# A change to a kernel

A Trainium2 kernel in raw Bass. Each change is traced through the code before it is run; then its result is given, and at the end why.

## The inputs

From the reference program:

~~~python
kernel_name = 'mk_rec_standalone_d1_rec_r8_f9ca40'
~~~

The reference program's inputs, by name, type and shape:

~~~text
r_user_idx: int32 [512]
r_context_idx: int32 [512, 3]
L0_rec_edge_index: int32 [2, 200000]
L0_rec_user_emb: float32 [12500, 32]
L0_rec_service_emb: float32 [6250, 32]
L0_rec_W1: float32 [32, 32]
L0_rec_b1: float32 [32]
L0_rec_W2: float32 [32, 32]
L0_rec_b2: float32 [32]
L0_rec_fc_W: float32 [128, 6250]
L0_rec_fc_b: float32 [6250]
~~~

## The kernel

This version passes the check below. Parts that the changes do not touch are left out, as marked.

~~~python
import concourse.bass as bass
from concourse import mybir
from contextlib import ExitStack
F32 = mybir.dt.float32
F16 = mybir.dt.float16
BF16 = mybir.dt.bfloat16
FP8 = mybir.dt.float8e4
I32 = mybir.dt.int32
I16 = mybir.dt.int16
U8 = mybir.dt.uint8
U16 = mybir.dt.uint16
U32 = mybir.dt.uint32
ALU = mybir.AluOpType
ACT = mybir.ActivationFunctionType
AX = mybir.AxisListType
P = 128
D = 32
D3 = 3 * D
N = 6250
NH = -(-N // P)
# ... lines 21 to 26 left out
USED = EC + 1
JH = -(-USED // P)
T = JH * P
# ... lines 30 to 33 left out
BANK = 512
PLO = 7
LEVELS = 15
SUBC = 1 << (LEVELS - PLO)
NS = -(-T // SUBC)
NQ2 = -(-NS * NH // P)
FRONT = 2 * BANK
LAST_ROWS = NS * NH - (NQ2 - 1) * P
# ... lines 42 to 47 stand in the diff
WIDE = USED + P
SHORT = 12
assert NS == 7 and NQ2 == 3 and T - MAIN == P and USED - MAIN <= 1 << SHORT - PLO
# ... lines 51 to 53 left out
MULT = 2
# ... lines 55 to 57 left out
BCOL = 130
NBATCH = USED // BCOL
BUFS = 3
BMAX = USED - (NBATCH - 1) * BCOL
# ... lines 62 to 68 stand in the diff
BANKS = 6
SLOTS = 3
RING = 2 * GC
PACE = (-22, -16, -10, -4)
EARLY_WORDS, WORDS_BY = 92, 102
# ... lines 74 to 80 stand in the diff
FC_PART = 1568
ONE8 = (0x42400000, 0x42E00000)
UNIT = 2.0 ** -9
# ... lines 84 to 95 left out
def sort_plan():
    plan, domain = [], "T"
    for level in range(1, LEVELS + 1):
        for bit in range(level - 1, -1, -1):
# ... lines 100 to 103 left out
            plan.append(("stage", level, bit, bit == level - 1 and level > 1, d))
    return plan
def batch_cols(n):
    return n * BCOL, (n + 1) * BCOL if n < NBATCH - 1 else USED
# ... lines 108 to 118 stand in the diff
def scale_of(g):
    return 2.0 ** (86 - (first_chunk(g) >> 23 - K_DCH))
def tiles_of(g):
    return NH * chunks_of(g)
def bytes_of(g):
    return -(-tiles_of(g) // 2) * 2 * P
def pairs_of(g):
    return -(-tiles_of(g) // PAIR)
# ... lines 127 to 135 stand in the diff
               W1, b1, W2, b2, fc_W, fc_b, out):
    table = nc.dram_tensor("context_table", (NP, D), F32).ap()
# ... lines 138 to 143 stand in the diff
    NQ = len(CHUNKS)
    NCH = [(c, min(BANK, N - c)) for c in range(0, N, BANK)]
    ZC = [(c, min(16, NH - c)) for c in range(0, NH, 16)]
    ctx = ExitStack()
    with ctx:
        def sem(name):
            return ctx.enter_context(nc.semaphore(name))
        def sb(name, shape, dt):
            return ctx.enter_context(nc.sbuf_tensor(name, shape, dt))
        diff = sb("diff", [P, P], F32)
        ident = sb("ident", [P, P], F32)
# ... lines 155 to 159 left out
        above = sb("above", [P, NH], F32)
        minus_one = sb("minus_one", [P, NH], F32)
        to_low = sb("to_low", [P, 2, P], F32)
        of_runs = sb("of_runs", [P, NS, 2 * NS], F32)
# ... lines 164 to 166 left out
        run_of = sb("run_of", [P, NQ2], F32)
# ... lines 168 to 178 left out
        base = sb("base", [P, NQ2], F32)
# ... lines 180 to 188 left out
        zero_row = sb("zero_row", [1, BANK], BF16)
        W1b = sb("W1b", [P, P], F32)
        W2b = sb("W2b", [P, P], F32)
        bias = sb("bias", [P, 2, D], F32)
# ... lines 193 to 199 stand in the diff
        count_T = sb("count_T", [P, NQ2, NH], F32)
        window = sb("window", [P, NQ2, NH], I32)
        flags = sb("flags", [P, 3], F32)
        bad = sb("bad", [1, 1], I32)
        worst = sb("worst", [1, 1], F32)
        y_s = sb("y_s", [P, 2, GC * D3], F32)
# ... lines 206 to 240 left out
        gath = at(o, RING * NQ2 * P * 4, F32).rearrange("p (k q t) -> p k q t", k=RING, q=NQ2)
# ... lines 242 to 249 left out
        X0 = at(X0_AT, NH * D * 4, F32).rearrange("p (h f) -> p h f", f=D)
        assert PARTS0 + 2 * PART_B <= X0_AT
        TB = T * 4
        SAME0 = adj_at[2]
        same = at(SAME0, JH * (P - MULT) * 4, F32).rearrange("p (j t) -> p j t", t=P - MULT)
        follow = at(SAME0 + TB, JH * MULT * 4, F32).rearrange("p (j k) -> p j k", k=MULT)
        same2 = at(SAME0 + TB + JH * MULT * 4, JH * MULT * 4, F32).rearrange("p (j k) -> p j k", k=MULT)
        KEYS0 = -(-(SAME0 + TB + 2 * JH * MULT * 4) // 64) * 64
        keys = [at(KEYS0 + k * TB, TB, F32) for k in range(2)]
# ... lines 259 to 266 left out
        block_diff = at(o, NS * NH * 4, F32).rearrange("p (s c) -> p s c", c=NH)
        o += NS * NH * 4
        row_sum = at(o, 2 * NS * NH * 4, F32)[0:NH, :].rearrange("p (a r) -> p a r", a=2)
# ... lines 270 to 278 left out
        before_row = []
# ... lines 280 to 282 left out
        to_block = at(o, (BLOCK0 + P + NH - 1) * 4, F32)
# ... lines 284 to 319 left out
        pp = [ctx.enter_context(nc.psum_tensor(f"pp{k}", [P, 2 * BANK], F32)) for k in range(3)]
        psY = ctx.enter_context(nc.psum_tensor("psY", [P, BANK], F32))
        psX = ctx.enter_context(nc.psum_tensor("psX", [P, BANK], F32))
# ... lines 323 to 326 left out
        ident_set, floats_set, bits_set = map(sem, ("ident_set", "floats_set", "bits_set"))
        dst_in, src_in, nodes_in, weights_in, heads_in, fc_in = map(sem, ("dst_in", "src_in", "nodes_in", "weights_in", "heads_in", "fc_in"))
        edges_set, consts, chain, sorted_to, front_sorted, turned, moved = map(sem, ("edges_set", "consts", "chain", "sorted_to", "front_sorted", "turned", "moved"))
        codes_set, places_set, pads_zero, words_ready, steps_ready, batch_used = map(sem, ("codes_set", "places_set", "pads_zero", "words_ready", "steps_ready", "batch_used"))
        counted, sums_set, glue_in, glue_out, root_in, root_out, dis_ready, windows = map(sem, ("counted", "sums_set", "glue_in", "glue_out", "root_in", "root_out", "dis_ready", "windows"))
        rest_ready, part_out, clamped, users_in = map(sem, ("rest_ready", "part_out", "clamped", "users_in"))
        ordered_out, follow_in, flags_set, flags_sum, bad_set = map(sem, ("ordered_out", "follow_in", "flags_set", "flags_sum", "bad_set"))
# ... lines 334 to 339 stand in the diff
        spilled = [sem(f"spilled{k}") for k in range(SLOTS)]
        loaded = [sem(f"loaded{k}") for k in range(5)]
        y2_done, y2_read, table_ready = map(sem, ("y2_done", "y2_read", "table_ready"))
        table_out = [sem(f"table_out{k}") for k in range(4)]
        rows_in = [sem(f"rows_in{b}") for b in range(BB)]
        feat_T, feat_copied, fc_mm, fc_read = map(sem, ("feat_T", "feat_copied", "fc_mm", "fc_read"))
        stored = [sem(f"stored{k}") for k in range(4)]
        g_edges, g_set, g_parted, g_x_ready, g_table, g_staged, g_stage_free = map(sem, ("g_edges", "g_set", "g_parted", "g_x_ready", "g_table", "g_staged", "g_stage_free"))
# ... lines 348 to 356 stand in the diff
                else:
                    on_turn(step, n % 2, stages, turns)
                    turns += 1
            return stages, turns
        skip = lambda *a: None
        STAGES, TURNS = walk(skip, skip)
        sorted_rows = keys[len(PLAN) % 2]
# ... lines 364 to 369 stand in the diff
        walk(skip, lambda step, cur, stages, turns: PIECES.append(PIECES[-1] + len(pieces_of(step[1]))))
        halves_of = lambda level, left: left == "T" or level == LEVELS or 1 << level - PLO < P
        SHORT_DONE = SHORT * (SHORT + 1) // 2
        LAST_TURN, DONE_TURN = TURNS - 1, TURNS - 2
# ... lines 374 to 395 left out
        for k in range(DONE_TURN + 1):
            n = max(-(-units_by(TURN_STAGES[k], k + 1) // UNITS), -(-words_by(TURN_STAGES[k], k) // WORDS)) - 1
            assert n < BUFS or tiles_by[k] >= batch_cols(n - BUFS)[1], (k, n)
        def dis_w(c, w):
# ... lines 400 to 406 stand in the diff
        def adj_tile(slot, n):
            return adj8[slot][:, n // 2, :, n % 2]
        def write_out(eng, mine):
            out_v = out.rearrange("(p b) n -> p b n", b=BB)
            for n in range(mine, BB * len(OUT_W), 2):
                b, j = divmod(n, len(OUT_W))
                eng.wait_ge(fc_read, b * len(NCH) + sum(1 for c, w in NCH if c < OUT_AT[j] + OUT_W[j]))
# ... lines 414 to 416 left out
        def _(sp):
            for row, tile, landed in ((1, dst_i, dst_in), (0, src_i, src_in)):
                sp.dma_start(tile[0:P // 2, 0:MAIN], edge_index[row, 0:MAIN * P // 2].rearrange("(p t) -> p t", t=MAIN)).then_inc(landed, 16)
                if row:
                    sp.wait_ge(edges_set, 1)
                sp.dma_start(tile[0:SIDE, USED:WIDE], edge_index[row, MAIN * P:EC * P].rearrange("(p t) -> p t", t=P)).then_inc(landed, 16)
# ... lines 423 to 425 left out
            sp.dma_start(X0[:, 0:FULL, :], service_emb[0:FULL * P, :].rearrange("(h l) f -> l h f", l=P)).then_inc(nodes_in, 16)
            sp.dma_start(X0[0:TAIL, FULL, :], service_emb[FULL * P:N, :]).then_inc(nodes_in, 16)
# ... lines 428 to 431 left out
            sp.dma_start(bias[:, 0, :], b1[None, :].to_broadcast((P, D))).then_inc(weights_in, 16)
            sp.dma_start(bias[:, 1, :], b2[None, :].to_broadcast((P, D))).then_inc(weights_in, 16)
            sp.dma_start(uidx[:], user_idx.rearrange("(p b) -> p b", p=P)).then_inc(heads_in, 16)
            sp.dma_start(cidx[:], context_idx.rearrange("(p b) c -> p b c", p=P)).then_inc(heads_in, 16)
            sp.wait_ge(gap_set, 1)
# ... lines 437 to 449 stand in the diff
                sp.dma_start(follow[:, j, :], runs).then_inc(follow_in, 16)
            sp.wait_ge(flags_set, 2)
            sp.dma_start(flag_table, flags[:]).then_inc(flags_sum, 16)
            sp.wait_ge(flags_sum, 16)
            sp.dma_start(flag_row, flag_table.rearrange("(o p) k -> o (p k)", o=1)).then_inc(flags_sum, 16)
            for g in range(NSPILL):
                for k in range(SPILL_PARTS):
                    a, b = (pairs_of(g) * n // SPILL_PARTS for n in (k, k + 1))
                    c, e = (min(n * PAIR // 2 * 2 * P, bytes_of(g)) for n in (a, b))
                    sp.wait_ge(evicted, pairs_before(g) + b)
                    sp.dma_start(spill[g, :, c:e], at(adj_at[g % SLOTS] + c, e - c, U8)).then_inc(spilled[g % SLOTS], 16)
            for k in range(SLOTS):
                sp.wait_ge(spilled[k], 16 * SPILL_PARTS * len(range(k, NSPILL, SLOTS)))
# ... lines 463 to 470 left out
            with sp.If(is_bad == 0):
                sp.wait_ge(filled, pairs_before(NG))
                for i in range(3, NG):
                    if i >= 5:
                        sp.wait_ge(y2_done, i - 4)
                    part = -(-bytes_of(ORDER[i]) // LOAD_PARTS)
# ... lines 477 to 498 left out
        def _(pool):
# ... lines 500 to 519 left out
            ins.then_inc(runs_set, 1)
            pool.wait_ge(runs_set, 2)
            pool.wait_ge(sorted_to, 2)
# ... lines 523 to 525 left out
            iota(octal[:], [[0, NH * GC], [1, 8]], 0, 0).then_inc(octal_set, 1)
            pool.wait_ge(clamped, 1)
            for b in range(BB):
                nc.gpsimd.indirect_dma_start(feat[:, b, 0:D], None, user_emb,
                    bass.IndirectOffsetOnAxis(ap=ucl[:, b:b + 1], axis=0)).then_inc(users_in, 16)
            pool.wait_ge(octal_set, 1)
            pool.wait_ge(batch_used, NBATCH)
# ... lines 533 to 552 stand in the diff
                pool.wait_ge(x_done, NG)
                iota(g_hi_wide, [[1, NH], [0, D]], 0, 0).then_inc(g_wide, 1)
                for layer in range(2):
                    pool.wait_ge(g_table, 16 * (layer + 1))
                    with pool.Fori(0, TURNS_G) as i:
                        pool.wait_ge(g_staged, i + (1 + layer * TURNS_G))
                        for j in range(U):
                            pool.wait_ge(g_slot_free, i * U + (j + 1 + layer * GT))
                            pool.sem_inc(g_turn, 1)
                            nc.gpsimd.indirect_dma_start(g_rows[j], None, messages,
                                bass.IndirectOffsetOnAxis(ap=g_stage[:, j:j + 1], axis=0)).then_inc(g_rows_in[j], 16)
            for k in range(4):
                pool.wait_ge(table_out[k], 16 * len(range(k, NG, 4)))
# ... lines 566 to 570 left out
        def _(act):
# ... lines 572 to 604 left out
            def on_turn(step, cur, stages, turns):
                steps(words_by(stages, turns))
                dst = keys[1 - cur]
                _, level, left = step
                half = 1 << max(level + 1 - PLO - 1, 0)
                h = 1 << (level - 1 - PLO if left == "T" else PLO - 1)
                for q, c, w in pieces_of(level):
                    act.wait_ge(turned, PIECES[turns] + q + 1)
# ... lines 613 to 623 left out
                if turns == DONE_TURN:
                    act.wait_ge(counted, 1)
                    nc.scalar.copy(sums_s[:, 0:BANK], psY[:, :])
# ... lines 627 to 641 stand in the diff
                k, used = ring_at(g, dd)
                act.wait_ge(gat[k], 16 * NQ2 * (used + 1))
                for q in range(NQ2):
                    tile = gath[0:rows_of(q), k, q, :]
                    ins = nc.scalar.activation(tile, tile, ACT.Identity, bias=neg_low[0:rows_of(q), q, d:d + 1], scale=scale_of(g))
                ins.then_inc(clipped, 1)
            def set_y(g):
# ... lines 649 to 652 left out
                nc.scalar.copy(y_s[:, g % 2, 0:w], psY[:, 0:w]).then_inc(y_set, 1)
            def copy_x(g):
# ... lines 655 to 658 left out
                nc.scalar.copy(x_T[0:w, :], psT[0:w, :]).then_inc(x_copied, 1)
# ... lines 660 to 662 left out
            for g in range(NG):
                if g >= SLOTS:
                    act.wait_ge(spilled[g % SLOTS], 16 * SPILL_PARTS * (g // SLOTS))
                    act.wait_ge(y_done, g - SLOTS + 1)
                if g == 2:
                    act.wait_ge(flags_set, 2)
                for k in range(pairs_of(g)):
                    gp = pairs_before(g) + k
                    n0, n1 = k * PAIR, min((k + 1) * PAIR, tiles_of(g))
# ... lines 672 to 683 stand in the diff
            is_bad = nc.scalar.value_load(bad[:], min_val=0, max_val=1)
            def write_table(i, g):
# ... lines 686 to 702 left out
        def _(dve):
            n_chain = [0]
            def link(ins):
                n_chain[0] += 1
                ins.then_inc(chain, 1)
                dve.wait_ge(chain, n_chain[0])
# ... lines 709 to 722 left out
            def block_constants():
# ... lines 724 to 733 left out
                V.tensor_tensor(run_ge[:], row_of[:].rearrange("p (q o) -> p q o", o=1).to_broadcast((P, NQ2, NS - 1)),
                                run_ends[:].rearrange("p (o k) -> p o k", o=1).to_broadcast((P, NQ2, NS - 1)), ALU.is_ge)
                link(V.tensor_scalar(dch_i[:], dch_i[:], K_DCH, None, ALU.logical_shift_left))
                V.tensor_scalar(dch_i[:], dch_i[:], GUARD, None, ALU.bitwise_or)
# ... lines 738 to 749 stand in the diff
                    V.tensor_scalar(same_bf[:, q, :], block_row[:, 0:NH], block_of[:, q:q + 1], None, ALU.is_equal)
                    V.tensor_scalar(before_row[q][:, 0:NS * NH - q * P], block_row[:, q * P:NS * NH], block_of[:, q:q + 1], None, ALU.is_equal)
                link(V.tensor_scalar(block_i[:], block_of[:], float(1 << K_BLK), None, ALU.mult))
# ... lines 753 to 759 left out
                V.tensor_tensor(low_key[:], low_key[:], unit_key[:].rearrange("p (o c) -> p o c", o=1).to_broadcast((P, NQ2, NH)), ALU.subtract).then_inc(low_set, 1)
# ... lines 761 to 768 left out
            def codes(side, node, up):
                step, way_up = half_c[:, 0:USED], one_s[:, 0:USED]
# ... lines 771 to 805 left out
            def exchange(o_low, o_high, low, high, turned_sign, low_sign=None):
                if low_sign is not None:
                    V.scalar_tensor_tensor(out=o_low, in0=low, scalar=low_sign, in1=high, op0=ALU.mult, op1=ALU.min)
                    return V.scalar_tensor_tensor(out=o_high, in0=low, scalar=low_sign, in1=high, op0=ALU.mult, op1=ALU.max)
                if turned_sign:
                    V.scalar_tensor_tensor(out=o_low, in0=high, scalar=-1.0, in1=low, op0=ALU.mult, op1=ALU.min)
                    return V.scalar_tensor_tensor(out=o_high, in0=high, scalar=-1.0, in1=low, op0=ALU.mult, op1=ALU.max)
                V.tensor_tensor(o_low, low, high, ALU.min)
                return V.tensor_tensor(o_high, low, high, ALU.max)
# ... lines 815 to 824 left out
            def glue(part):
                if part == 0:
                    dve.wait_ge(glue_out, 1)
                    V.tensor_copy(column_diff, psX[:, 0:HIGH - 2]).then_inc(glue_in, 1)
                elif part == 1:
                    dve.wait_ge(glue_out, 2)
                    V.tensor_copy(block_diff.rearrange("p s c -> p (s c)"), psY[:, 0:NS * NH]).then_inc(glue_in, 1)
                elif part == 2:
                    dve.wait_ge(glue_out, 3)
                    link(V.tensor_scalar(deg[:], psX[:, 128:128 + NH], 1.0, None, ALU.add))
                    V.reciprocal(tmp49[:], deg[:]).then_inc(root_in, 1)
# ... lines 836 to 863 stand in the diff
                h = 1 << (bit if domain == "T" else bit - PLO)
                neg = mirror and domain == "J"
# ... lines 866 to 876 left out
                if to_turn or from_turn:
                    if from_turn:
                        dve.wait_ge(moved, PIECES[turns - 1] + FRONT // BANK)
                    direct = from_turn and halves_of(level, "J" if domain == "T" else "T")
# ... lines 881 to 885 left out
                    if from_turn:
                        dve.wait_ge(moved, PIECES[turns])
# ... lines 888 to 894 left out
                ins.then_inc(sorted_to, 1)
            def on_turn(step, cur, stages, turns):
                histogram(units_by(stages, turns + 1))
                if turns == HIST_END + 1:
# ... lines 899 to 912 stand in the diff
            def flag_rows():
                link(V.tensor_tensor(same, rows[:, :, MULT:P], rows[:, :, 0:P - MULT], ALU.is_equal))
                V.scalar_tensor_tensor(out=same, in0=rows[:, :, MULT:P], scalar=pad, in1=same, op0=ALU.is_lt, op1=ALU.mult,
                                       accum_out=flags[:, 1:2]).then_inc(flags_set, 1)
            def flag_ends():
                dve.wait_ge(follow_in, 16 * JH)
# ... lines 919 to 928 stand in the diff
                dve.wait_ge(clipped, fetched_before(g + 1))
                if g >= 2:
                    dve.wait_ge(picked, fetched_before(g - 1))
                V.tensor_scalar(mk16[:, k0:k0 + w, :, :].rearrange("p k q t -> p (k q t)"), gath[:, k0:k0 + w, :, :].rearrange("p k q t -> p (k q t)"),
                                0.0, 32768.0, ALU.max, ALU.min).then_inc(masked, 1)
            def group_fields(g):
# ... lines 935 to 938 left out
                V.tensor_copy(code.bitcast(F32)[:, 0:nt], psX[:, 0:nt]).then_inc(fields, 1)
# ... lines 940 to 960 left out
            def one_hots(g, h):
                ha, nt = first_half(g), tiles_of(g)
                a, b = (0, ha) if h == 0 else (ha, nt)
                if h == 0:
                    dve.wait_ge(made1, g + 1)
                if g:
                    dve.wait_ge(filled, pairs_before(g - 1) + first_half(g - 1) // PAIR if h == 0 else pairs_before(g))
                n = b - a
                V.tensor_tensor(src32[h][:, 0:n * 32].rearrange("p (n v w) -> p n v w", w=8, v=4),
                                octets[:, a:b, :].rearrange("p n (o w) -> p n o w", o=1).to_broadcast((P, n, 4, 8)),
                                quads[:, :, a:b].rearrange("p v (n o) -> p n v o", o=1).to_broadcast((P, n, 4, 8)), ALU.mult)
                for i in range(8):
                    ins = V.tensor_scalar(dst32[h][:, i, :, 0:n], bit32[:, :, a:b].bitcast(I32), abs(6 - i), TWOS,
                                          ALU.logical_shift_left if i <= 6 else ALU.arith_shift_right, ALU.bitwise_and)
                ins.then_inc(hot_ready, 1)
# ... lines 976 to 995 left out
            def post_split(g):
                dve.wait_ge(z_done, g + 1)
                split_z(g, link, xs[:, g % 2, 0:chunks_of(g), :]).then_inc(x_done, 1)
            def set_bad():
                dve.wait_ge(flags_sum, 32)
                link(V.tensor_reduce(worst[:], flag_row, axis=AX.X, op=ALU.max))
                V.tensor_scalar(bad[:], worst[:], 0.0, None, ALU.is_gt).then_inc(bad_set, 1)
            group_masks(0)
# ... lines 1004 to 1023 stand in the diff
                    flag_ends()
                post_sum(g)
# ... lines 1026 to 1029 left out
            def to_table(i, g, x, joined):
                w = chunks_of(g)
                joined(V.tensor_tensor(x, x, dis_w(first_chunk(g), w), ALU.mult))
                V.tensor_tensor(x, x, bias[:, 1:2, :].to_broadcast((P, w, D)), ALU.add).then_inc(table_ready, 1)
# ... lines 1034 to 1117 left out
        def _(pe):
            MM = nc.tensor.matmul
# ... lines 1120 to 1123 left out
            for r in range(4):
                mine = range(4 * r, min(4 * r + 4, NW))
# ... lines 1126 to 1159 left out
            def on_turn(step, cur, stages, turns):
                src = keys[cur]
# ... lines 1162 to 1173 left out
                if turns == DONE_TURN:
                    count_tiles(USED)
                    MM(psY[:, :], zero_row[0:1, 0:P], zero_row[0:1, :], start=False, stop=True)
                    MM(pp[2][:, 0:BANK], zero_row[0:1, 0:P], zero_row[0:1, :], start=False, stop=True).then_inc(counted, 1)
# ... lines 1178 to 1180 left out
                    ins.then_inc(glue_out, 1)
                    for s in range(NS):
                        ins = MM(psY[:, NH * s:NH * (s + 1)], sums_s[:, ROWS * s:ROWS * (s + 1)], next_block[:], start=True, stop=True)
                    ins.then_inc(glue_out, 1)
                    pe.wait_ge(glue_in, 1)
                    halves = column_diff.rearrange("p (c k) -> p k c", k=2)
# ... lines 1187 to 1215 stand in the diff
                pe.wait_ge(masked, g + 1)
                if dd == 0 and g:
                    pe.wait_ge(fields, g)
                if dd == 0 and g > 2:
                    pe.wait_ge(x_done, g - 2)
                o = psX[:, 0:NH * c].rearrange("p (b c) -> p b c", c=c)[:, :, dd]
                for q in range(NQ2):
                    ins = MM(o, mkb[0:rows_of(q), k, q, :], same_bf[0:rows_of(q), q, :], start=(q == 0), stop=(q == NQ2 - 1))
                ins.then_inc(picked, 1)
            def pair(g, k):
# ... lines 1226 to 1236 left out
                ins.then_inc(filled, 1)
            def stationary(layer, b):
                return parts[layer][:, b, :, :].rearrange("p k f -> p (k f)")
# ... lines 1240 to 1245 stand in the diff
                    spread(psY, 0, g % SLOTS, n, c)
            def spread(tile, layer, slot, n, c):
                b, dd = divmod(n, c)
# ... lines 1249 to 1255 left out
            def turn_x(g):
# ... lines 1257 to 1260 left out
                nc.tensor.transpose(psT[0:w, :], xs[:, g % 2, 0:chunks_of(g), :].rearrange("p h f -> p (h f)"), ident[:]).then_inc(x_turned, 1)
            def linear_x(g):
                w = chunks_of(g) * D
                pe.wait_ge(x_copied, g + 1)
# ... lines 1265 to 1271 stand in the diff
                for k in range(pairs_of(g)):
                    pair(g, k)
                    if k < LAG:
                        if g:
                            aggregate(*late[k])
                            if k == LAG - 1:
                                own_rows(psY, 0, g - 1).then_inc(y_done, 1)
                    elif k > LAG:
# ... lines 1280 to 1286 stand in the diff
                        turn_x(g - 1)
                    if g and k == turns_x(g)[2]:
                        linear_x(g - 1)
            g = NG - 1
            for k in range(pairs_of(g) - LAG, pairs_of(g)):
                aggregate(g, k)
            own_rows(psY, 0, g).then_inc(y_done, 1)
# ... lines 1294 to 1374 left out
~~~

## The check

Each version is built for the chip and then run in the instruction-level simulator with its race detector on. The run must end, and the outputs must be finite and agree with the reference within bounds. A version can fail by a data race, a semaphore race, a deadlock, NaN or inf, wrong values, a read of memory that it has not written, or a refusal by the build. The simulator fills memory that was never written with NaN and refuses most reads of bytes that still belong to an earlier tile.

## Change 1, to the kernel above

~~~diff
--- before.py
+++ after.py
@@ -42,6 +42,7 @@
 GAP = P
 SPAN = SUBC * P + GAP
 LAST_SPAN = (T - (NS - 1) * SUBC) * P + GAP
+LOW_SPAN = P * P + GAP
 BLOCK0 = P - 1
 MAIN = USED // P * P
 SIDE = EC - MAIN
@@ -62,7 +63,9 @@
 UNITS = 8
 WORDS = HW
 GC = 4
-SIZES = [1, 2, 2] + [GC] * 11
+SIZES = [2, 2, GC, 1] + [GC] * 10
+FIRSTS = [0, 2, 4, 48] + [8 + GC * k for k in range(10)]
+EARLY_GROUPS, EARLY = 2, 4
 NG = len(SIZES)
 NW = -(-NH // GC)
 PAIR = 8
@@ -74,7 +77,14 @@
 COUNTED_LATE = 66
 W1_FROM, W1_EVERY = 14, 6
 EARLY_UNITS, EARLY_BY = 2 * UNITS, 20
-FIRST_PACE = {3: (1, 3, 5, 7), 4: (9, 13, 17, 21)}
+RAMP = 4
+RAMP_RELATIVES = {
+    0: {5: [(2, 0)], 10: [(2, 1)]},
+    1: {1: [(2, 2)], 5: [(2, 3)], 10: [(3, 0)]},
+    2: {2: [(4, 0)], 7: [(4, 1)], 12: [(4, 2)], 17: [(4, 3)]},
+    3: {},
+    4: {1: [(5, 0)], 4: [(5, 1)], 7: [(5, 2)], 10: [(5, 3)], 14: [(6, 0)], 17: [(6, 1)], 20: [(6, 2)], 23: [(6, 3)]},
+}
 LAG = 3
 SPILL_PARTS = 4
 LOAD_PARTS = 4
@@ -108,11 +118,11 @@
 def chunks_of(g):
     return SIZES[g]
 def first_chunk(g):
-    return sum(SIZES[1:g]) if g else sum(SIZES[1:])
+    return FIRSTS[g]
 def fetched_before(g):
     return sum(SIZES[:g])
 def group_of(b):
-    return next((g for g in range(1, NG) if b < first_chunk(g) + SIZES[g]), 0)
+    return next(g for g in range(NG) if first_chunk(g) <= b < first_chunk(g) + SIZES[g])
 def ring_at(g, dd):
     n = (g % 2) * GC + GC - chunks_of(g) + dd
     return n, len([k for k in range(g % 2, g, 2) if dd >= chunks_of(g) - chunks_of(k)])
@@ -127,9 +137,13 @@
 def first_half(g):
     return tiles_of(g) // 2 // PAIR * PAIR
 def turns_x(g):
-    return (16, 17, 19) if SIZES[g] == GC else (10, 11, 12)
-def relative_at(g):
-    return ((4, 5), (3, 5, 7, 9), (3, 5, 7, 9))[g] if g < 3 else (5, 8, 11, 14)
+    return {GC: (16, 17, 19), 2: (10, 11, 12), 1: (4, 5, 6)}[SIZES[g]]
+def relatives_at(g, k):
+    if g in RAMP_RELATIVES:
+        return RAMP_RELATIVES[g].get(k, ())
+    return [(g + 2, dd) for dd in range(GC) if k == (5, 8, 11, 14)[dd] and g + 2 < NG]
+def pick_at(g):
+    return {0: 6, 1: 7, 2: 12, 3: 3, 4: 12}.get(g, 2)
 def pairs_before(g):
     return sum(pairs_of(k) for k in range(g))
 def gcn_kernel(nc, user_idx, context_idx, edge_index, user_emb, service_emb,
@@ -138,6 +152,7 @@
     spill = nc.dram_tensor("adjacency_spill", (NG, P, SLOT_BYTES), U8).ap()
     messages = nc.dram_tensor("message_table", (NP, D), F32).ap()
     ordered = nc.dram_tensor("ordered_keys", ((NS - 1) * SPAN + LAST_SPAN, 1), F32).ap()
+    ordered_low = nc.dram_tensor("ordered_low_halves", (NS * LOW_SPAN, 1), F32).ap()
     flag_table = nc.dram_tensor("flag_table", (P, 3), F32).ap()
     PLAN = sort_plan()
     CHUNKS = [(c, min(BANK, T - c)) for c in range(0, T, BANK)]
@@ -193,7 +208,10 @@
         deg = sb("deg", [P, NH], F32)
         dis = sb("dis", [P, NH], F32)
         tmp49 = sb("tmp49", [P, NH], F32)
-        once = sb("once", [P, NH], F32)
+        once = sb("once", [P, NH + NQ2 * EARLY], F32)
+        low_base = sb("low_base", [P, NQ2], F32)
+        low_f = sb("low_f", [P, NQ2, EARLY], F32)
+        low_window = sb("low_window", [P, NQ2, EARLY], I32)
         step49 = sb("step49", [P, NH], F32)
         next_less = sb("next_less", [P, HIGH - 2], F32)
         next_block = sb("next_block", [P, NH], F32)
@@ -334,6 +352,8 @@
         gat = [sem(f"gat{k}") for k in range(RING)]
         low_set = sem("low_set")
         gap_set, gap_out, runs_set, gath_clear = map(sem, ("gap_set", "gap_out", "runs_set", "gath_clear"))
+        half_to, half_front, half_turned, half_moved = ([sem(f"{name}_{half}") for half in ("low", "high")] for name in ("half_to", "half_front", "half_turned", "half_moved"))
+        low_out = sem("low_out")
         clipped, masked, picked, fields, made1, hot_ready = map(sem, ("clipped", "masked", "picked", "fields", "made1", "hot_ready"))
         filled, evicted, y_done, y_set, x_set, x_turned, x_copied, z_done, x_done = map(sem, ("filled", "evicted", "y_done", "y_set", "x_set", "x_turned", "x_copied", "z_done", "x_done"))
         blocks_zero, octal_set, w1_turned, w1_copied, w1_done, w1_set = map(sem, ("blocks_zero", "octal_set", "w1_turned", "w1_copied", "w1_done", "w1_set"))
@@ -348,9 +368,9 @@
         g_slot_free, g_spread_ready, g_mm, g_summed, g_x_set, g_turned, g_added, g_turn, g_wide = map(sem, ("g_slot_free", "g_spread_ready", "g_mm", "g_summed", "g_x_set", "g_turned", "g_added", "g_turn", "g_wide"))
         g_copied, g_z, g_chain = map(sem, ("g_copied", "g_z", "g_chain"))
         g_rows_in = [sem(f"g_rows_in{k}") for k in range(U)]
-        def walk(on_stage, on_turn):
+        def walk(on_stage, on_turn, plan=PLAN):
             stages = turns = 0
-            for n, step in enumerate(PLAN):
+            for n, step in enumerate(plan):
                 if step[0] == "stage":
                     on_stage(step, n % 2, stages, turns)
                     stages += 1
@@ -364,6 +384,13 @@
         rows = sorted_rows.rearrange("p (j t) -> p j t", t=P)
         TURN_STAGES = []
         walk(skip, lambda step, cur, stages, turns: TURN_STAGES.append(stages))
+        HALF_J, HALF_T = PLAN[-2 * PLO - 1:-PLO - 1], PLAN[-PLO:]
+        HEAD = PLAN[:-2 * PLO - 1]
+        assert PLAN[-PLO - 1][0] == "turn" and all(e[0] == "stage" for e in HALF_J + HALF_T) and HALF_J[0][2] == LEVELS - 2
+        HEAD_STAGES, _ = walk(skip, skip, HEAD)
+        HALF_TURN = len(HEAD) + PLO
+        HALF_PIECES = ((0, BANK // P), (BANK // P, MAIN // (2 * P)))
+        half_of = lambda tile, half: tile[:, 0:MAIN].rearrange("p (s two c) -> p s two c", two=2, c=P)[:, :, half, :]
         cols_of = lambda level: T if level <= SHORT else MAIN
         pieces_of = lambda level: [(q, c, w) for q, (c, w) in enumerate(CHUNKS) if c < cols_of(level)]
         PIECES = [0]
@@ -400,7 +427,7 @@
             return dis[:, c:c + w].rearrange("p (h o) -> p h o", o=1).to_broadcast((P, w, D))
         subset_at = lambda s, a, b: ordered[s * SPAN + a:s * SPAN + b, :]
         rows_of = lambda q: P if q < NQ2 - 1 else LAST_ROWS
-        ORDER = list(range(NG - SLOTS, NG)) + list(range(NG - SLOTS - 1, -1, -1))
+        ORDER = list(range(NG - SLOTS, NG)) + sorted(range(NG - SLOTS), key=lambda g: (-SIZES[g], -g))
         KEPT = [g % SLOTS for g in ORDER[:SLOTS]] + [3, 4]
         place2 = [KEPT[i % 5] for i in range(NG)]
         NSPILL = NG - 3
@@ -437,13 +464,18 @@
             whole = ordered[0:(NS - 1) * SPAN, :].rearrange("(s e) o -> s (e o)", e=SPAN)
             sp.dma_start(whole[:, SUBC * P:SPAN], y_s[0:NS - 1, 0, 0:GAP]).then_inc(gap_out, 16)
             sp.dma_start(subset_at(NS - 1, LAST_SPAN - GAP, LAST_SPAN).rearrange("(s e) o -> s (e o)", e=GAP), y_s[0:1, 0, 0:GAP]).then_inc(gap_out, 16)
-            sp.wait_ge(sorted_to, STAGES + 1)
+            low_rows = ordered_low.rearrange("(s e) o -> s (e o)", e=LOW_SPAN)
+            sp.dma_start(low_rows[:, P * P:LOW_SPAN], y_s[0:NS, 0, 0:GAP]).then_inc(gap_out, 16)
+            sp.wait_ge(half_to[0], 2 * PLO)
+            for a, b in ((0, 4), (4, NS)):
+                sp.dma_start(low_rows[a:b, 0:P * P].rearrange("s (q t) -> q s t", t=P), rows[:, 2 * a:2 * b - 1:2, :]).then_inc(low_out, 16)
+            sp.wait_ge(half_to[1], 2 * PLO)
             for s in range(NS):
                 w = min(SUBC, T - s * SUBC)
                 sp.dma_start(subset_at(s, 0, w * P).rearrange("(j q t) o -> q j (t o)", q=P, t=P),
                              rows[:, s * SUBC // P:(s * SUBC + w) // P, :]).then_inc(ordered_out, 16)
             sp.wait_ge(ordered_out, 16 * NS)
-            sp.wait_ge(gap_out, 32)
+            sp.wait_ge(gap_out, 48)
             for j in range(JH):
                 s, c = divmod(j * P, SUBC)
                 runs = subset_at(s, (c + 1) * P, (c + 1) * P + P * P).rearrange("(q t) o -> q (t o)", t=P)[:, 0:MULT]
@@ -533,20 +565,23 @@
             nc.gpsimd.memset(gath[LOW:P, :, NQ2 - 1, :], 0.0).then_inc(gath_clear, 1)
             pool.wait_ge(gath_clear, 1)
             pool.wait_ge(windows, 1)
-            pool.wait_ge(gap_out, 32)
-            pool.wait_ge(ordered_out, 16 * NS)
+            pool.wait_ge(gap_out, 48)
+            pool.wait_ge(low_out, 32)
             for g in range(NG):
+                if g == EARLY_GROUPS:
+                    pool.wait_ge(ordered_out, 16 * NS)
                 for dd in range(chunks_of(g)):
                     d = first_chunk(g) + dd
                     k, _ = ring_at(g, dd)
                     if g >= 2 and dd == 0:
                         pool.wait_ge(masked, g - 1)
-                    if g >= 3:
-                        pool.wait_ge(filled, FIRST_PACE[g][dd] if g in FIRST_PACE else pairs_before(g - 2) + PACE[dd])
+                    if g > RAMP:
+                        pool.wait_ge(filled, pairs_before(g - 2) + PACE[dd])
+                    table_of, places = (ordered_low, low_window) if g < EARLY_GROUPS else (ordered, window)
                     for q in range(NQ2):
                         n = rows_of(q)
-                        nc.gpsimd.indirect_dma_start(gath[0:n, k, q, :], None, ordered,
-                            bass.IndirectOffsetOnAxis(ap=window[0:n, q, d:d + 1], axis=0)).then_inc(gat[k], 16)
+                        nc.gpsimd.indirect_dma_start(gath[0:n, k, q, :], None, table_of,
+                            bass.IndirectOffsetOnAxis(ap=places[0:n, q, d:d + 1], axis=0)).then_inc(gat[k], 16)
             pool.wait_ge(bad_set, 1)
             is_bad = nc.gpsimd.value_load(bad[:], min_val=0, max_val=1)
             with pool.If(is_bad == 1):
@@ -627,15 +662,25 @@
                     nc.scalar.copy(sums_s[:, BANK:NS * ROWS], pp[2][:, 0:NS * ROWS - BANK]).then_inc(sums_set, 1)
                     act.wait_ge(root_in, 1)
                     nc.scalar.activation(dis[:], tmp49[:], ACT.Sqrt).then_inc(root_out, 1)
-            walk(skip, on_turn)
-            for k in range(3):
+            walk(skip, on_turn, HEAD)
+            def copy_half(half):
+                dst = keys[1 - HALF_TURN % 2]
+                for piece, (a, b) in enumerate(HALF_PIECES):
+                    act.wait_ge(half_turned[half], piece + 1)
+                    nc.scalar.copy(half_of(dst, half)[:, a:b, P // 2:P],
+                                   pp[half][:, a * P:b * P].rearrange("p (s c) -> p s c", c=P)[:, :, P // 2:P]).then_inc(half_moved[half], 1)
+            def cast_part(k):
                 act.wait_ge(rest_ready, k + 1)
                 nc.scalar.copy(parts[0][:, :, k, :], X0).then_inc(part_out, 1)
+            copy_half(0)
+            cast_part(0)
             act.wait_ge(low_set, 1)
             for g in range(NG):
                 d, w = first_chunk(g), chunks_of(g)
                 ins = nc.scalar.mul(neg_low[:, :, d:d + w], low_key[:, :, d:d + w], -scale_of(g))
             ins.then_inc(low_set, 1)
+            copy_half(1)
+            cast_part(1)
             act.wait_ge(low_set, 2)
             def relative(g, dd):
                 d = first_chunk(g) + dd
@@ -672,12 +717,14 @@
                     m0, m1 = n0 // 2, -(-n1 // 2)
                     act.wait_ge(filled, gp + 1)
                     nc.scalar.copy(adj16[g % SLOTS][:, m0 * P:m1 * P], bank(gp)[:, 0:(m1 - m0) * P]).then_inc(evicted, 1)
+                    if g == 0 and k == 1:
+                        cast_part(2)
                     if g and k == LAG - 1:
                         set_y(g - 1)
                     if g and k == turns_x(g)[1]:
                         copy_x(g - 1)
-                    if g + 2 < NG and k in relative_at(g):
-                        relative(g + 2, relative_at(g).index(k))
+                    for at_g, dd in relatives_at(g, k):
+                        relative(at_g, dd)
             set_y(NG - 1)
             copy_x(NG - 1)
             act.wait_ge(bad_set, 1)
@@ -738,12 +785,15 @@
                 V.tensor_scalar(wide_i[:], step_i[:], 1.0, 54.0, ALU.mult, ALU.add)
                 V.tensor_tensor(next_less[:], ident[:, 0:HIGH - 2], next_less[:], ALU.subtract)
                 V.memset(flags[:], 0.0)
+                V.memset(once[:], 0.0)
+                V.memset(low_f[:], 0.0)
                 V.tensor_tensor(row_f[:, 0:1], row_i[:, 0:1], row_i[:, 1:2], ALU.add)
                 link(V.tensor_reduce(run_of[:], run_ge[:], axis=AX.X, op=ALU.add))
                 V.tensor_scalar(unit_key[:].bitcast(I32), wide_i[:], 23, None, ALU.logical_shift_left)
                 V.tensor_tensor(next_block[:], next_less[:, 0::2], next_less[:, 1::2], ALU.add)
                 V.tensor_scalar(row_f[:, 0:1], row_f[:, 0:1], -1.0, 15.5, ALU.mult, ALU.add)
                 V.tensor_scalar(base[:], run_of[:], float(SPAN), None, ALU.mult)
+                V.tensor_scalar(low_base[:], run_of[:], float(LOW_SPAN), None, ALU.mult)
                 link(V.scalar_tensor_tensor(out=block_of[:], in0=run_of[:], scalar=-float(NH), in1=row_of[:], op0=ALU.mult, op1=ALU.add))
                 V.tensor_scalar(row_f[:, 0:1], row_f[:, 0:1], sign[:, 5:6], 15.5, ALU.mult, ALU.add)
                 for q in range(NQ2):
@@ -836,28 +886,30 @@
                 elif part == 3:
                     dve.wait_ge(glue_out, 4)
                     V.tensor_copy(count_T[:], psY[:, 0:64 * NQ2].rearrange("p (q c) -> p q c", c=64)[:, :, 0:NH])
-                    V.tensor_scalar(once[:], psY[:, 256:256 + NH], float(P), None, ALU.is_gt)
-                    link(V.tensor_copy(row_sum.rearrange("p a (s c) -> p (a s) c", c=NH),
-                                       psY[0:NH, 192:192 + 2 * NS].rearrange("p (s o) -> p s o", o=1).to_broadcast((NH, 2 * NS, NH))))
-                    V.tensor_reduce(flags[:, 0:1], once[:], axis=AX.X, op=ALU.max).then_inc(glue_in, 1)
+                    V.tensor_copy(row_sum.rearrange("p a (s c) -> p (a s) c", c=NH),
+                                  psY[0:NH, 192:192 + 2 * NS].rearrange("p (s o) -> p s o", o=1).to_broadcast((NH, 2 * NS, NH))).then_inc(glue_in, 1)
                 elif part == 4:
-                    dve.wait_ge(glue_out, 5)
-                    for rows_in_q, q0, q1 in ((P, 0, NQ2 - 1), (LAST_ROWS, NQ2 - 1, NQ2)):
-                        ins = V.tensor_tensor(window[0:rows_in_q, q0:q1, :],
-                                              psX[0:rows_in_q, 64 * q0:64 * q1].rearrange("p (q c) -> p q c", c=64)[:, :, 0:NH],
-                                              base[0:rows_in_q, q0:q1].rearrange("p (q o) -> p q o", o=1).to_broadcast((rows_in_q, q1 - q0, NH)), ALU.add)
-                    ins.then_inc(windows, 1)
+                    dve.wait_ge(glue_out, 6)
+                    for n, q0, q1 in ((P, 0, NQ2 - 1), (LAST_ROWS, NQ2 - 1, NQ2)):
+                        starts = psX[0:n, 64 * q0:64 * q1].rearrange("p (q c) -> p q c", c=64)
+                        spread_base = lambda tile, w: tile[0:n, q0:q1].rearrange("p (q o) -> p q o", o=1).to_broadcast((n, q1 - q0, w))
+                        V.tensor_tensor(low_f[0:n, q0:q1, :], starts[:, :, 0:EARLY], spread_base(low_base, EARLY), ALU.add)
+                        V.tensor_scalar(once[0:n, NH + q0 * EARLY:NH + q1 * EARLY].rearrange("p (q c) -> p q c", c=EARLY),
+                                        starts[:, :, 0:EARLY], float(P * P - 2 * P), None, ALU.is_gt)
+                        ins = V.tensor_tensor(window[0:n, q0:q1, :], starts[:, :, 0:NH], spread_base(base, NH), ALU.add)
+                    link(ins)
+                    V.tensor_scalar(low_window[:], low_f[:], 0.0, None, ALU.max).then_inc(windows, 1)
+                elif part == 5:
+                    link(V.tensor_scalar(once[:, 0:NH], psX[:, 256:256 + NH], float(P), None, ALU.is_gt))
+                    V.tensor_reduce(flags[:, 0:1], once[:], axis=AX.X, op=ALU.max)
             def newton():
                 dve.wait_ge(root_out, 1)
                 link(V.tensor_tensor(step49[:], dis[:], dis[:], ALU.mult))
                 link(V.tensor_tensor(step49[:], step49[:], deg[:], ALU.mult))
                 link(V.tensor_scalar(step49[:], step49[:], -0.5, 1.5, ALU.mult, ALU.add))
                 V.tensor_tensor(dis[:], dis[:], step49[:], ALU.mult).then_inc(dis_ready, 1)
-            GLUE_AT = {TURN_STAGES[DONE_TURN] + d: part for part, d in enumerate((5, 6, 7, 11, 14))}
             def on_stage(step, cur, stages, turns):
                 histogram(units_by(stages, turns))
-                if stages in GLUE_AT:
-                    glue(GLUE_AT[stages])
                 _, level, bit, mirror, domain = step
                 s, t = keys[cur], keys[1 - cur]
                 dve.wait_ge(sorted_to, stages + 1)
@@ -899,14 +951,40 @@
                     dve.wait_ge(weights_in, 16 * (2 * GC + 2))
                     V.tensor_scalar(W2b[:], W2b[:], 1 / UNIT, None, ALU.mult)
                     clamp_indices()
-                if turns == LAST_TURN:
-                    dve.wait_ge(batch_used, NBATCH)
-                    V.memset(follow, 0.0)
-                    dve.wait_ge(w1_set, 4)
-                    newton()
-                    dve.wait_ge(dis_ready, 1)
-                    V.scalar_tensor_tensor(out=X0, in0=X0, scalar=1 / UNIT, in1=dis_w(0, NH), op0=ALU.mult, op1=ALU.mult).then_inc(rest_ready, 1)
-            walk(on_stage, on_turn)
+            walk(on_stage, on_turn, HEAD)
+            def half_stage(half, k, a, b, direct=False):
+                step = (HALF_J + HALF_T)[k]
+                n = len(HEAD) + k + (1 if k >= PLO else 0)
+                s, t = keys[n % 2], keys[1 - n % 2]
+                h = 1 << (step[2] if step[4] == "T" else step[2] - PLO)
+                side = lambda tile, which: half_of(tile, half)[:, a:b, :].rearrange("p s (m two h) -> p s m two h", two=2, h=h)[:, :, :, which, :]
+                low = pp[half][:, a * P:b * P].rearrange("p (s m two h) -> p s m two h", s=b - a, two=2, h=h)[:, :, :, 0, :] if direct else side(s, 0)
+                return exchange(side(t, 0), side(t, 1), low, side(s, 1), False)
+            def half_columns(half, glue_at):
+                for k in range(PLO):
+                    if k in glue_at:
+                        glue(glue_at[k])
+                    if k == 0:
+                        dve.wait_ge(sorted_to, HEAD_STAGES + 1)
+                    else:
+                        dve.wait_ge(half_to[half], k)
+                    if k < PLO - 1:
+                        half_stage(half, k, 0, HALF_PIECES[-1][1]).then_inc(half_to[half], 1)
+                    else:
+                        half_stage(half, k, *HALF_PIECES[0]).then_inc(half_front[half], 1)
+                        half_stage(half, k, *HALF_PIECES[1]).then_inc(half_to[half], 1)
+            def half_rows(half, glue_at):
+                for k in range(PLO, 2 * PLO):
+                    if k in glue_at:
+                        glue(glue_at[k])
+                    dve.wait_ge(half_to[half], k)
+                    if k > PLO:
+                        half_stage(half, k, 0, HALF_PIECES[-1][1]).then_inc(half_to[half], 1)
+                    else:
+                        for piece, (a, b) in enumerate(HALF_PIECES):
+                            dve.wait_ge(half_moved[half], piece + 1)
+                            ins = half_stage(half, k, a, b, True)
+                        ins.then_inc(half_to[half], 1)
             def less_part(k):
                 dve.wait_ge(part_out, k)
                 V.tensor_tensor(X0, X0, parts[0][:, :, k - 1, :], ALU.subtract).then_inc(rest_ready, 1)
@@ -919,10 +997,18 @@
                 link(V.tensor_tensor(same2, rows[:, :, P - MULT:P], follow, ALU.is_equal))
                 V.scalar_tensor_tensor(out=same2, in0=follow, scalar=pad, in1=same2, op0=ALU.is_lt, op1=ALU.mult,
                                        accum_out=flags[:, 2:3]).then_inc(flags_set, 1)
+            half_columns(0, {2: 0, 4: 1, 5: 2})
+            dve.wait_ge(batch_used, NBATCH)
+            V.memset(follow, 0.0)
+            dve.wait_ge(w1_set, 4)
+            newton()
+            dve.wait_ge(dis_ready, 1)
+            V.scalar_tensor_tensor(out=X0, in0=X0, scalar=1 / UNIT, in1=dis_w(0, NH), op0=ALU.mult, op1=ALU.mult).then_inc(rest_ready, 1)
+            half_rows(0, {PLO + 2: 3})
+            glue(4)
+            half_columns(1, {})
             less_part(1)
-            dve.wait_ge(sorted_to, STAGES + 1)
-            flag_rows()
-            less_part(2)
+            half_rows(1, {PLO + 2: 5})
             def group_masks(g):
                 w = chunks_of(g)
                 k0, _ = ring_at(g, 0)
@@ -1004,20 +1090,25 @@
             dve.wait_ge(octal_set, 1)
             group_fields(0)
             one_hots(0, 0)
+            less_part(2)
+            group_masks(1)
             one_hots(0, 1)
-            group_masks(1)
             group_fields(1)
             for g in range(NG):
                 if g + 1 < NG:
                     one_hots(g + 1, 0)
-                if g == 0:
-                    one_hots(1, 1)
-                if g + 2 < NG:
+                if g >= RAMP and g + 2 < NG:
                     group_masks(g + 2)
                 if g:
                     post_split(g - 1)
-                if g and g + 1 < NG:
+                if g + 1 < NG:
                     one_hots(g + 1, 1)
+                if g == 0:
+                    dve.wait_ge(half_to[0], 2 * PLO)
+                    dve.wait_ge(half_to[1], 2 * PLO)
+                    flag_rows()
+                if g < RAMP:
+                    group_masks(g + 2)
                 if g + 2 < NG:
                     group_fields(g + 2)
                 if g == 0:
@@ -1187,29 +1278,42 @@
                     for k in range(2):
                         ins = MM(psX[:, 128:128 + NH], to_low[:, k, :], halves[:, k, :], start=(k == 0), stop=(k == 1))
                     ins.then_inc(glue_out, 1)
-                if turns == LAST_TURN:
-                    pe.wait_ge(glue_in, 2)
-                    pe.wait_ge(runs_set, 2)
-                    for q in range(NQ2):
-                        mine = [s for s in range(NS) if -P < P * q - NH * s < NH]
-                        for s in mine:
-                            a = BLOCK0 + P * q - NH * s
-                            MM(psY[:, 64 * q:64 * q + NH], to_block[:, a:a + P], block_diff[:, s, :], start=(s == mine[0]), stop=(s == mine[-1]))
-                    for s in range(NS):
-                        MM(psY[0:NH, 192:192 + 2 * NS], block_diff[:, s, :], of_runs[:, s, :], start=(s == 0), stop=(s == NS - 1))
-                    for s in range(NS):
-                        ins = MM(psY[:, 256:256 + NH], to_block[:, BLOCK0:BLOCK0 + P], block_diff[:, s, :], start=(s == 0), stop=(s == NS - 1))
-                    ins.then_inc(glue_out, 1)
-                    pe.wait_ge(glue_in, 3)
-                    for q in range(NQ2):
-                        n = rows_of(q)
-                        o = psX[0:n, 64 * q:64 * q + NH]
-                        for k in range(q + 1):
-                            MM(o, before_row[k][:, (q - k) * P:(q - k) * P + n], count_T[:, k, :], start=(k == 0), stop=False)
-                        MM(o, row_sum[:, 0, q * P:q * P + n], above[0:NH, :], start=False, stop=False)
-                        ins = MM(o, row_sum[:, 1, q * P:q * P + n], minus_one[0:NH, :], start=False, stop=True)
-                    ins.then_inc(glue_out, 1)
-            walk(skip, on_turn)
+            walk(skip, on_turn, HEAD)
+            def turn_half(half):
+                src = keys[HALF_TURN % 2]
+                for piece, (a, b) in enumerate(HALF_PIECES):
+                    if piece == 0:
+                        pe.wait_ge(half_front[half], 1)
+                    else:
+                        pe.wait_ge(half_to[half], PLO)
+                    for s in range(a, b):
+                        c = (2 * s + half) * P
+                        ins = nc.tensor.transpose(pp[half][:, s * P:(s + 1) * P], src[:, c:c + P], ident[:])
+                    ins.then_inc(half_turned[half], 1)
+            pe.wait_ge(glue_in, 2)
+            pe.wait_ge(runs_set, 2)
+            for q in range(NQ2):
+                mine = [s for s in range(NS) if -P < P * q - NH * s < NH]
+                for s in mine:
+                    a = BLOCK0 + P * q - NH * s
+                    MM(psY[:, 64 * q:64 * q + NH], to_block[:, a:a + P], block_diff[:, s, :], start=(s == mine[0]), stop=(s == mine[-1]))
+            for s in range(NS):
+                ins = MM(psY[0:NH, 192:192 + 2 * NS], block_diff[:, s, :], of_runs[:, s, :], start=(s == 0), stop=(s == NS - 1))
+            ins.then_inc(glue_out, 1)
+            turn_half(0)
+            for s in range(NS):
+                ins = MM(psX[:, 256:256 + NH], to_block[:, BLOCK0:BLOCK0 + P], block_diff[:, s, :], start=(s == 0), stop=(s == NS - 1))
+            ins.then_inc(glue_out, 1)
+            pe.wait_ge(glue_in, 3)
+            for q in range(NQ2):
+                n = rows_of(q)
+                o = psX[0:n, 64 * q:64 * q + NH]
+                for k in range(q + 1):
+                    MM(o, before_row[k][:, (q - k) * P:(q - k) * P + n], count_T[:, k, :], start=(k == 0), stop=False)
+                MM(o, row_sum[:, 0, q * P:q * P + n], above[0:NH, :], start=False, stop=False)
+                ins = MM(o, row_sum[:, 1, q * P:q * P + n], minus_one[0:NH, :], start=False, stop=True)
+            ins.then_inc(glue_out, 1)
+            turn_half(1)
             def pick(g, dd):
                 c = chunks_of(g)
                 k, _ = ring_at(g, dd)
@@ -1240,6 +1344,8 @@
             def aggregate(g, k):
                 c = chunks_of(g)
                 pe.wait_ge(evicted, pairs_before(g) + k + 1)
+                if k == 0 and g == 0:
+                    pe.wait_ge(part_out, 3)
                 if k == 0 and g:
                     pe.wait_ge(y_set, g)
                 for n in range(k * PAIR, min((k + 1) * PAIR, tiles_of(g))):
@@ -1265,7 +1371,6 @@
                 MM(psZ[:, 0:w], x_T[0:w, :], W2b[0:w, 0:w], start=True, stop=True).then_inc(z_done, 1)
             for dd in range(chunks_of(0)):
                 pick(0, dd)
-            pe.wait_ge(part_out, 3)
             for g in range(NG):
                 late = [(g - 1, pairs_of(g - 1) - LAG + k) for k in range(LAG)] if g else []
                 mine = [(g, k) for k in range(pairs_of(g) - LAG)]
@@ -1280,7 +1385,7 @@
                         if k == LAG + 1:
                             aggregate(*mine[0])
                         aggregate(*mine[k - LAG])
-                    late_pick = k - (4 if g == 1 else 2)
+                    late_pick = k - pick_at(g)
                     if g + 1 < NG and 0 <= late_pick < chunks_of(g + 1):
                         pick(g + 1, late_pick)
                     if g and k == turns_x(g)[0]:
~~~

### Trace

1. The hunks in order:
- `LOW_SPAN` is added. `SIZES` becomes `[2, 2, 4, 1] + [4]*10`, with explicit `FIRSTS`.
- `FIRST_PACE` gives way to `RAMP_RELATIVES`. `turns_x` and `pick_at` are re-timed.
- DRAM `ordered_low`; SBUF `once` widened; `low_base`, `low_f`, `low_window` added; semaphores `half_*` and `low_out` added.
- `walk` covers only `HEAD`; `HALF_J`, `HALF_T`, `HALF_PIECES` and `half_of` cover the last 14 stages and the last turn.
- `ORDER` is sorted by size.
- SP stores low halves; Pool gathers groups 0 and 1 from `ordered_low`.
- ACT: `copy_half`, `cast_part`, re-timed `relative`.
- DVE: glue parts 3 to 5, the half stages, the reordered group loop.
- PE: `turn_half`, once-sums moved from `psY` to `psX[:, 256:305]`, moved picks.

2. Geometry. `NS == 7` and SUBC = 256 allow T = 1664 or 1792; the `half_of` split by 256 needs MAIN = 1536, so T = 1664. `HALF_PIECES` is (0,4),(4,6). Level 15 ends with bits 14..7, a turn, then bits 6..0, so `HALF_J` is bits 13..7 and `HEAD` ends after bit 14, which separates the 128-column halves. The remaining h values 64..1 stay inside a half.

3. Buffer parity. Is the direct stage reading the buffer ACT filled? Stage k=6 writes `keys[(len(HEAD)+7)%2]`, which `turn_half` reads as `keys[HALF_TURN % 2]`. ACT writes `keys[1 - HALF_TURN % 2]`, and stage k=7 has n = HALF_TURN+1, the same buffer. Its low side comes from `pp[half]`, its high side from the 64 copied columns. Stage 13 writes `keys[len(PLAN)%2]`, which is `sorted_rows`. Closed.

4. PSUM in the halves. `pp[half]` holds 768 of 1024 columns, piece 0 in one bank and piece 1 in the next. DVE reads piece p only after `half_moved[half]` reaches p+1, by which time ACT and PE are done with that bank. Each direct exchange has one PSUM and one SBUF tensor input, within the limit the Trainium skill's PSUM page gives for VectorE. Closed.

5. Glue counts. `glue_out` goes: 1 column, 2 block, 3 degree, 4 row sums, 5 once, 6 windows. Part 3 waits 4, part 4 waits 6, part 5 follows it on DVE. Can the once-MM on `psX` meet part 2's read of `psX[:, 128:...]`? That MM follows `turn_half(0)`, which waits `half_front[0]`, raised at k=6, after glue(2) at k=5. The next `psX` writer is `pick(0, ...)`, behind `masked`, which DVE raises after part 5. `glue_in` reaches 3 at part 3, as PE expects.

6. Low table. `rows[:, 0:7:2]` gives blocks 0,2,4,6 and `rows[:, 8:13:2]` gives 8,10,12; JH is 13, so all exist. `low_rows` gets 128·128 elements plus the 128 gap for each of 7 subsets; Pool waits `gap_out` 48 and `low_out` 32, matching three and two stores. `low_f` and `once` are memset before partial writes, so the rows above 87 in the third part are defined. `FIRSTS` covers chunks 0-1, 2-3, 4-7, 48, 8-47 once each, and the early groups use only chunks below `EARLY`.

7. ACT order. Pair counts are 13, 13, 25, 7, 25 for groups 0 to 4. `RAMP_RELATIVES` issues group 2 (4 entries), 3, 4, then 5 and 6 during g=4, all at k below the pair count; from g=5 the rule resumes with group 7. `clipped` therefore counts in group order.

8. First loop trips. In DVE iteration 0, `group_masks(2)` needs `clipped` 8, whose last `relative(2,3)` is at ACT g=1, k=5. The hots for group 1 precede it on DVE, so PE can fill those pairs. `group_fields(2)` then needs the picks of group 2, which PE issues at g=1, k=7..10. `turn_x(0)` is at g=1, k=10, and in the loop body `pick(g + 1, late_pick)` precedes `turn_x(g - 1)`. The last pick is therefore issued before PE stops for x. This leaves no slack but closes.

9. The same test for the other groups. g=2: `pick(3,0)` at k=12, `turn_x(1)` at k=16; fine. g=4: picks of group 5 at k=12..15, `turn_x(3)` at k=16; fine. g≥5: picks at k=2..5, turn at 16; fine.

10. g=3 has size 1: ceil(49/8) = 7 pairs, k = 0..6. `pick_at(3)` is 3, so `pick(4,0..3)` falls at k=3,4,5,6. `turns_x(3)` is (4,5,6), so `turn_x(2)` falls at k=4, after `pick(4,1)` but before `pick(4,2)` and `pick(4,3)`. Can `turn_x(2)` go ahead without those two picks?

11. The matrix operand `xs[:, g % 2, ...]` of `turn_x(2)` is group 2's x, made after `set_y(2)` (ACT g=3, k=2) by `post_sum(2)`. The DVE loop order in iteration 2 is `one_hots(3,0)`, `post_split(1)`, `one_hots(3,1)`, `group_masks(4)`, `group_fields(4)`, then `post_sum(2)`:
`if g + 2 < NG:` / `group_fields(g + 2)` / ... / `post_sum(g)`.
`group_fields(4)` converts `psX[:, 0:nt]` with nt = 196, the interleaved output of all four picks of group 4, so it must have `picked` at fetched_before(5) = 13.

12. The cycle: PE at g=3, k=4 waits for `x_set` 3; DVE raises it in `post_sum(2)`, queued behind `group_fields(4)`; that needs `picked` 13; PE's picks 12 and 13 are `pick(4,2)` and `pick(4,3)` at k=5 and 6, behind the waiting turn. PE keeps the order of its waits and matmuls, and DVE is a strict FIFO, as the Trainium skill's TensorE page states, so neither gets past. `group_masks(4)` does not unlock it: its `clipped` 13 comes from ACT at g=2, k=17, already past.

13. The wait lines in `turn_x`, `group_fields` and `post_sum` are among those left out. The printed data flow leaves little freedom: `xs` for group 2 needs `y_s` of group 2, `x_set` is the semaphore named for it, and `fields` covers the whole of `psX[:, 0:nt]`. If a wait were missing, PE would read `xs` unordered, a data race instead. In the earlier version, pick(g+1) ended by k=5 and turns began at k=10, so no such cycle existed.

14. Remaining places. `pick(4,0)` waits `x_done` 2 from `post_split(1)`, after `linear_x(1)` at g=2, k=19; satisfied. The LAG logic with 7 pairs gives `mine` 0..3 at k=4,4,5,6; complete.

15. Weighing: the half sort, low table and glue close. The size-1 group puts `turn_x(2)` at k=4 inside the pick window 3..6, which closes a PE-DVE cycle on every schedule. The forecast is a hang with PE waiting for x of group 2 and DVE waiting for the picks of group 4.

Verdict before the run: it deadlocks (chance of passing: 9 in 100).

### Result

The version deadlocked.

~~~text
DeadlockException: Deadlock detected!
simulate(): machine quiescent with 6 timeline(s) still parked — deadlock:
  Core 0: PE waits for DVE, DVE waits for PE.
  The program has branches, so an instruction said to be still to come may never run.
  Core 0: PE is stuck at I-8282 (EventSemaphore, just before kernel.py:1367): x_set (Sem171) is 2 and must be >= 3. DVE I-3656 (TensorScalarPtr, kernel.py:1068) would add 1, but comes 24 instructions after I-3625, where DVE is stuck; 11 more instructions would add to it.
  Core 0: DVE is stuck at I-3625 (EventSemaphore, just before kernel.py:1025): picked (Sem163) is 11 and must be >= 13. PE I-8305 (Matmult, kernel.py:1327) would add 1, but comes 20 instructions after I-8282, where PE is stuck; 37 more instructions would add to it.
  Core 0: PL is stuck at I-586 (EventSemaphore, just before kernel.py:583): masked (Sem162) is 5 and must be >= 6. DVE I-3694 (TensorScalarPtr, kernel.py:1018) would add 1, but comes 52 instructions after I-3625, where DVE is stuck; 8 more instructions would add to it.
  Core 0: SP is stuck at I-142 (DMACopy, kernel.py:492): evicted (Sem168) is 56 and must be >= 58. ACT I-1737 (TensorCopy, kernel.py:719) would add 1, but ACT is stuck at it; 251 more instructions would add to it.
  Core 0: ACT is stuck at I-1737 (TensorCopy, kernel.py:719): filled (Sem167) is 56 and must be >= 57. PE I-8292 (Matmult, kernel.py:1339) would add 1, but comes 9 instructions after I-8282, where PE is stuck; 251 more instructions would add to it.
~~~

## Trying a fix

Step 12 found this cycle: PE stands at `x_set` 2 of 3, and DVE at `picked` 11 of 13. Group 4's last two picks must precede `turn_x(2)` at k=4. Setting `pick_at(3)` to 1 places all four at k=1..4, ahead of that turn, and fits seven pairs.

~~~diff
--- before.py
+++ after.py
@@ -144,5 +144,5 @@
     return [(g + 2, dd) for dd in range(GC) if k == (5, 8, 11, 14)[dd] and g + 2 < NG]
 def pick_at(g):
-    return {0: 6, 1: 7, 2: 12, 3: 3, 4: 12}.get(g, 2)
+    return {0: 6, 1: 7, 2: 12, 3: 1, 4: 12}.get(g, 2)
 def pairs_before(g):
     return sum(pairs_of(k) for k in range(g))
~~~

`pick(4, 3)` now precedes `turn_x(2)` in the body of k=4, so `picked` reaches 13 and DVE can reach `post_sum(2)`. The earlier first pick needs `masked` 5, `fields` 4 and `x_done` 2, all of which can be raised from work through group 2 and `one_hots(3, 1)`. Group 5's picks at k=12..15 also precede the turn at 16. The remaining risk is a fault hidden later, in the size-sorted second layer or its left-out waits. Chance of passing: 82 in 100.

The patched version passed the check.

The run confirms the forecast: the cycle is gone, and no later fault shows, the second layer included; the patched version was not run on a chip. It is a cure: with PE's wait on `x_set` kept, all four picks are issued before it. It gives up two pairs of slack, since `pick(4, 0)` asks for `masked` 5 at k = 1. Starting the turn at k = 6 instead would put the `copy_x` and `linear_x` steps that follow it at k = 6 too, since group 3's pairs end at k = 6.

## Why change 1 failed

The rule is that every pick which DVE's queue needs before it can raise `x_set` has to stand before the turn in PE's queue. It follows from the code's own queue order and semaphore counts. In the earlier kernel the picks ended by k = 5 and the turns began at 10 or later. The Trainium skill's TensorE page gives in-order matmuls and a strict FIFO on VectorE, so a chip would hang too.

The trace in hindsight. Steps 10 to 12 decided it and hold.

Step 5 is false where it says "The next `psX` writer is `pick(0, ...)`": after the once-sums PE writes the window sums into `o = psX[0:n, 64 * q:64 * q + NH]`, at columns up to 176, before any pick. They miss columns 256 to 304, and part 4 waits `glue_out` 6, raised on the last of them, before part 5 reads on DVE, so the finding there stands.

Step 13 rested on left-out waits, and its fallback of a data race was a guess; the message settles that PE does wait on `x_set` and DVE on `picked`. The pass of the patched version agrees with the findings that the half sort and the low table close, for the simulator only.

To carry over. When a group shrinks and its per-pair schedule is re-timed, list for that group which picks PE issues before each x turn, and compare with what the other engine must finish, in its own queue order, before it can raise the semaphore that the turn awaits.
